# A change to a kernel

A Trainium2 kernel in Tile for eight cores. Each change is traced through the code before it is run; then its result is given, and at the end why.

## The inputs

From the reference program:

~~~python
kernel_name = 'mk_xattn_ffn_d1_seqx_r4_a4951e'
~~~

The reference program's inputs, by name, type and shape, before any split over the cores:

~~~text
x: bfloat16 [32, 112, 512]
ctx_512: bfloat16 [32, 375, 128]
L0_xattn_Wq: bfloat16 [512, 512]
L0_xattn_Wkv_expand: bfloat16 [1024, 128]
L0_xattn_Wout: bfloat16 [512, 512]
L0_ffn_gate_w: bfloat16 [8, 512]
L0_ffn_expert_fc1: bfloat16 [8, 352, 512]
L0_ffn_expert_fc2: bfloat16 [8, 352, 512]
L0_ffn_expert_proj: bfloat16 [8, 512, 352]
L0_ffn_shared_fc1: bfloat16 [1408, 512]
L0_ffn_shared_fc2: bfloat16 [1408, 512]
L0_ffn_shared_proj: bfloat16 [512, 1408]
L0_ffn_shared_gate_w: bfloat16 [1, 512]
~~~

## The kernel

This version passes the check below.

~~~python
import contextlib
import concourse.bass as bass
from concourse import mybir
from concourse.libnrt import PhysicalAddress, get_dma_mask_from_physical, logical_to_physical_core_id
BF = mybir.dt.bfloat16
F32 = mybir.dt.float32
U32 = mybir.dt.uint32
ACT = mybir.ActivationFunctionType
ALU = mybir.AluOpType
AX = mybir.AxisListType
CAP = 160
FULL = 448
NB = 4
S = 112
D8 = ("core_a", "core_b", "hbm")
def input_shard_spec():
    return {
        "x": (D8, None, None),
        "ctx_512": (D8, None, None),
        "L0_ffn_expert_fc1": (D8, None, None),
        "L0_ffn_expert_fc2": (D8, None, None),
        "L0_ffn_expert_proj": (None, D8, None),
        "L0_ffn_shared_fc1": (D8, None),
        "L0_ffn_shared_fc2": (D8, None),
        "L0_ffn_shared_proj": (D8, None),
    }
def kernel(tc, ins, outs):
    nc = tc.nc
    x, ctx = ins["x"], ins["ctx_512"]
    Wq, Wkv, Wout = ins["L0_xattn_Wq"], ins["L0_xattn_Wkv_expand"], ins["L0_xattn_Wout"]
    gw, sgw = ins["L0_ffn_gate_w"], ins["L0_ffn_shared_gate_w"]
    ef1, ef2, ep = ins["L0_ffn_expert_fc1"], ins["L0_ffn_expert_fc2"], ins["L0_ffn_expert_proj"]
    sf1, sf2, sp = ins["L0_ffn_shared_fc1"], ins["L0_ffn_shared_fc2"], ins["L0_ffn_shared_proj"]
    out = outs[0]
    xs_d = nc.dram_tensor("xs_d", [8 * FULL, 512], BF)
    o_d = nc.dram_tensor("o_d", [8 * FULL, 512], BF)
    cnt = [0]
    def evac(o, i):
        cnt[0] += 1
        if cnt[0] % 2:
            nc.scalar.copy(o, i)
        else:
            nc.vector.tensor_copy(o, i)
    with (
        tc.sbuf_pool(name="const", bufs=1) as cp,
        tc.sbuf_pool(name="wts", bufs=1) as wp,
        tc.psum_pool(name="ps", bufs=8) as pp,
        contextlib.ExitStack() as stack,
    ):
        def mmtile(shape, dt=F32):
            return pp.tile(shape, dt, name="mm", tag="mm", bufs=8)
        evA = wp.tile([128, 8, 2, 4, 176], BF, name="evA")
        evB = wp.tile([128, 8, 2, 4, 352], BF, name="evB")
        evC = wp.tile([128, 8, 4, 3, 2, 64], BF, name="evC")
        evD = wp.tile([128, 8, 11, 64], BF, name="evD")
        evL = wp.tile([128, 2, 4, 3, 128], BF, name="evL")
        ident = cp.tile([128, 128], BF, name="ident")
        ones = cp.tile([128, 128], BF, name="ones")
        triu = cp.tile([S, S], BF, name="triu")
        iota8 = cp.tile([S, 8], F32, name="iota8")
        iotaE = cp.tile([S, 8], F32, name="iotaE")
        xsb = cp.tile([S, NB, 512], BF, name="xsb")
        gwT = cp.tile([128, 4, 9], BF, name="gwT")
        oh = cp.tile([S, NB, 2, 8], F32, name="oh")
        msel = cp.tile([S, NB, 8], BF, name="msel")
        top = cp.tile([S, NB, 8], F32, name="top")
        tix = cp.tile([S, NB, 8], U32, name="tix")
        tixf = cp.tile([S, NB, 2], F32, name="tixf")
        lg = cp.tile([S, NB, 9], F32, name="lg")
        pos = cp.tile([S, NB, 8], F32, name="pos")
        jk = cp.tile([S, NB, 2, 8], F32, name="jk")
        slf = cp.tile([S, NB, 2], F32, name="slf")
        exw = cp.tile([S, NB, 8], F32, name="exw")
        es = cp.tile([S, NB, 1], F32, name="es")
        wts = cp.tile([S, NB, 2], F32, name="wts")
        sig = cp.tile([S, NB, 1], F32, name="sig")
        slot = cp.tile([S, NB, 2], U32, name="slot")
        halfc = cp.tile([S, 2], F32, name="halfc")
        nc.vector.memset(halfc[:], -0.5)
        def rstd_of(stat_in, n, pool, tag, bufs=1):
            st = pool.tile([S, n, 6], F32, name="st" + tag, bufs=bufs)
            mv = pool.tile([S, n, 2], F32, name="mv" + tag, bufs=bufs)
            rs = pool.tile([S, n, 1], F32, name="rs" + tag, bufs=bufs)
            for i in range(n):
                nc.vector.bn_stats(st[:, i, :], stat_in[i])
                nc.vector.bn_aggr(mv[:, i, :], st[:, i, :])
            nc.gpsimd.tensor_scalar_add(rs[:], mv[:, :, 1:2], 1e-5)
            nc.gpsimd.tensor_tensor(rs[:, :, 0], rs[:, :, 0], halfc[:, 0:n], ALU.pow)
            return mv, rs
        if True:
            stack2 = stack.enter_context(contextlib.ExitStack())
            ap = stack2.enter_context(tc.sbuf_pool(name="attn", bufs=1))
            ctxT = ap.tile([128, FULL], BF, name="ctxT")
            wkT = ap.tile([128, 1024], BF, name="wkT")
            woT = ap.tile([128, 4, 512], BF, name="woT")
            qT = ap.tile([128, 4, FULL], BF, name="qT")
            kT = ap.tile([128, 4, FULL], BF, name="kT")
            vv = ap.tile([S, NB, 16, 33], BF, name="vv")
            E = ap.tile([128, 16, S], BF, name="E")
            mask4 = ap.tile([S, 1, S], BF, name="mask4")
            Mt = [ap.tile([S, 128], BF, name="Mt%d" % b) for b in range(NB)]
            mp = stack.enter_context(tc.sbuf_pool(name="mid", bufs=1, side="right", reuse_waits="tile"))
            wq2 = mp.tile([128, 2, 4, 512], BF, name="wq2", tag="tx")
            xnT = mp.tile([128, 4, FULL], BF, name="xnT", tag="txn")
            rawB = mp.tile([88, 2, 4, 512], BF, name="rawB", tag="ths", padded_shape=[128, 2, 4, 616])
            wor = mp.tile([128, 4, 512], BF, name="wor", tag="two")
            sp_ = stack2.enter_context(tc.sbuf_pool(name="start", bufs=1))
            stack.enter_context(tc.manual_schedule())
            def raw(shape, name):
                return sp_.tile(shape, BF, name=name)
            wqr, wqT = wq2[:, 0], wq2[:, 1]
            ctxr = raw([S, NB, 128], "ctxr")
            wkr = raw([128, 8, 128], "wkr")
            xns = [sp_.tile([S, 512], BF, name="xn", tag="xn", bufs=4) for b in range(NB)]
            rawA = raw([88, 2, 2, 512], "rawA")
            mnA = raw([128, 2, 4, 176], "mnA")
            gr = sp_.tile([S, 512], BF, name="gr", tag="xn", bufs=4)
            rawC = raw([128, 4, 352], "rawC")
            rawD = raw([128, 4, 128], "rawD")
            rawE = raw([64, 8, 48], "rawE")
            rawF = raw([64, 3, 8, 16], "rawF")
            mnB = raw([128, 2, 4, 352], "mnB")
            mnC = raw([128, 4, 3, 2, 64], "mnC")
            mnD = raw([128, 11, 64], "mnD")
            xv = x[:, :, :].rearrange("b p c -> p b c")
            nc.sync.dma_start(out=xsb[:, 0:2], in_=xv[:, 0:2])
            wqv = Wq[:, :].rearrange("(k p) c -> p k c", p=128)
            nc.scalar.dma_start(out=wqr[:, :, 0:256], in_=wqv[:, :, 0:256])
            nc.scalar.dma_start(out=wqr[:, :, 256:512], in_=wqv[:, :, 256:512])
            nc.sync.dma_start(out=xsb[:, 2:4], in_=xv[:, 2:4])
            nc.scalar.dma_start(out=wkr[:], in_=Wkv[:, :].rearrange("(k p) c -> p k c", p=128))
            nc.sync.dma_start(out=ctxr[:], in_=ctx[:, 0:S, :].rearrange("b p c -> p b c"))
            nc.sync.dma_start(out=rawA[:, 0], in_=sf1[:, :].rearrange("(k p) c -> p k c", p=88))
            nc.sync.dma_start(out=rawA[:, 1], in_=sf2[:, :].rearrange("(k p) c -> p k c", p=88))
            for f, wsrc in enumerate((ef1, ef2)):
                nc.sync.dma_start(out=rawB[:, f], in_=wsrc[0, :, :].rearrange("(k p) c -> p k c", p=88))
            nc.sync.dma_start(out=wor[:], in_=Wout[:, :].rearrange("(k p) c -> p k c", p=128))
            for e2 in range(2):
                nc.sync.dma_start(out=rawC[64 * e2:64 * e2 + 64],
                                  in_=ep[:, :, :].rearrange("(a t) c f -> t c a f", t=2)[e2])
            spv = sp[:, :].rearrange("c (r f) -> c r f", r=8)
            nc.sync.dma_start(out=rawD[0:64], in_=spv[:, 0:4, 0:128])
            nc.sync.dma_start(out=rawD[64:128], in_=spv[:, 4:8, 0:128])
            nc.sync.dma_start(out=rawE[:], in_=spv[:, :, 128:176])
            nc.sync.dma_start(out=gr[0:8, :], in_=gw[:, :])
            nc.sync.dma_start(out=gr[8:9, :], in_=sgw[:, :])
            nc.vector.memset(ones[:], 1.0)
            nc.gpsimd.affine_select(out=ident[:], in_=ones[:], pattern=[[-1, 128]], compare_op=ALU.is_equal,
                                    fill=0.0, base=0, channel_multiplier=1)
            wt = mmtile([128, 512])
            for _ in range(32):
                nc.tensor.matmul(wt[:, 0:128], ones[:], ones[:], start=True, stop=True)
            nc.vector.memset(mnD[:], 0.0)
            nc.vector.memset(mask4[:], 0.0)
            nc.vector.memset(E[:], 0.0)
            nc.vector.memset(vv[:, :, :, 32:33], 1.0)
            nc.gpsimd.affine_select(out=mask4[:], in_=mask4[:], pattern=[[0, 1], [-1, S]], compare_op=ALU.is_ge,
                                    fill=-1e30, base=0, channel_multiplier=1)
            cc_block = contextlib.ExitStack()
            cc = cc_block.enter_context(tc.collective(replica_groups=[list(range(8))],
                                                      shared_outs=[evA[:], evB[:], evC[:], evD[:]], sems=4))
            def send(i, ev, o, m):
                cc.remote_dma_broadcast_einops(o, m, remote_sem=cc.sems[i], repeat="R p f -> S p R f")
                cc.wait_inc(cc.sems[i], 16, acquire=[ev[:]])
            for p in range(2):
                mv, rs = rstd_of([xsb[:, 2 * p, :], xsb[:, 2 * p + 1, :]], 2, sp_, "1_%d" % p)
                for i in range(2):
                    b = 2 * p + i
                    nc.vector.tensor_scalar(xns[b][:], xsb[:, b, :], mv[:, i, 0:1], rs[:, i, :], ALU.subtract, ALU.mult)
            for b in range(NB):
                nc.gpsimd.tensor_copy(Mt[b][:, 0:S], mask4[:, 0, :])
            nc.gpsimd.affine_select(out=E[:], in_=E[:], pattern=[[0, 16], [-1, S]], compare_op=ALU.not_equal,
                                    fill=1.0, base=0, channel_multiplier=1)
            nc.gpsimd.affine_select(out=E[:], in_=E[:], pattern=[[-1, 16], [0, S]], compare_op=ALU.not_equal,
                                    fill=1.0, base=-S, channel_multiplier=1)
            def tr_half(src, dst, h, copy):
                t = mmtile([128, 1024], BF)
                for c2 in range(2):
                    cc_ = h * 2 + c2
                    for k in range(4):
                        o = c2 * 512 + k * 128
                        nc.tensor.transpose(t[:, o:o + 128], src[:, k, cc_ * 128:cc_ * 128 + 128], ident[:])
                copy(dst[:, 2 * h:2 * h + 2, :].rearrange("p a b -> p (a b)"), t[:])
            for h in range(2):
                tr_half(wqr, wqT, h, nc.scalar.copy)
            t = mmtile([128, 1024], BF)
            for k in range(8):
                nc.tensor.transpose(t[:, k * 128:k * 128 + 128], wkr[:, k, :], ident[:])
            nc.scalar.copy(wkT[:], t[:])
            t = mmtile([128, 1024], BF)
            for b in range(NB):
                nc.tensor.transpose(t[:, b * S:b * S + S], ctxr[:, b, :], ident[0:S, 0:S])
            nc.scalar.copy(ctxT[:], t[:, 0:448])
            for f in range(2):
                t = mmtile([128, 1024], BF)
                for c in range(4):
                    for k in range(2):
                        o = c * 176 + k * 88
                        nc.tensor.transpose(t[:, o:o + 88], rawA[:, f, k, c * 128:c * 128 + 128], ident[0:88, 0:88])
                evac(mnA[:, f].rearrange("p a b -> p (a b)"), t[:, 0:704])
            send(0, evA, evA[:].rearrange("p r a b c -> p r (a b c)"), mnA[:].rearrange("p a b c -> p (a b c)"))
            for g in range(4):
                t = mmtile([128, 512])
                nc.tensor.matmul(t[:, 0:448], wkT[:, g * 128:g * 128 + 128], ctxT[:], start=True, stop=True)
                nc.vector.tensor_copy(kT[:, g, :], t[:, 0:448])
            for b in range(NB):
                t = mmtile([128, 1024], BF)
                for c in range(4):
                    nc.tensor.transpose(t[:, c * S:c * S + S], xns[b][:, c * 128:c * 128 + 128], ident[0:S, 0:S])
                nc.scalar.copy(xnT[:, :, b * S:(b + 1) * S], t[:, 0:448].rearrange("p (a q) -> p a q", a=4))
            for b in range(NB):
                t = mmtile([S, 512])
                nc.tensor.matmul(t[:], ctxT[:, b * S:b * S + S], wkT[:, 512:1024], start=True, stop=True)
                nc.vector.tensor_copy(vv[:, b, :, 0:32], t[:].rearrange("p (h d) -> p h d", h=16))
            for g in range(4):
                t = mmtile([128, 512])
                for c in range(4):
                    nc.tensor.matmul(t[:, 0:448], wqT[:, c, g * 128:g * 128 + 128], xnT[:, c, :], start=c == 0, stop=c == 3)
                nc.scalar.mul(qT[:, g, :], t[:, 0:448], 1.0 / (32.0 ** 0.5))
            nc.gpsimd.affine_select(out=triu[:], in_=ones[0:S, 0:S], pattern=[[1, S]], compare_op=ALU.is_gt,
                                    fill=0.0, base=0, channel_multiplier=-1)
            nc.gpsimd.iota(iota8[:], [[1, 8]], base=0, channel_multiplier=0, allow_small_or_imprecise_dtypes=True)
            nc.gpsimd.iota(iotaE[:], [[FULL, 8]], base=0, channel_multiplier=0, allow_small_or_imprecise_dtypes=True)
            nc.gpsimd.tensor_copy(rawF[:].rearrange("p l r i -> p r l i"), rawE[:].rearrange("p r (l i) -> p r l i", l=3))
            for k in range(2):
                nc.sync.dma_start(
                    out=xs_d[:, :].rearrange("(e r) c -> e r c", e=8)[:, 80 * k:80 * k + 80, :].rearrange("e p c -> p e c"),
                    in_=mnD[0:80].rearrange("p a b -> p (a b)")[:, 0:512].rearrange("p (o c) -> p o c", o=1).to_broadcast([80, 8, 512]))
            def fill_b(f, h):
                def go():
                    t = mmtile([128, 1024], BF)
                    for c2 in range(2):
                        c = h * 2 + c2
                        for k in range(4):
                            o = c2 * 352 + k * 88
                            nc.tensor.transpose(t[:, o:o + 88], rawB[:, f, k, c * 128:c * 128 + 128], ident[0:88, 0:88])
                    (nc.vector.tensor_copy if h else nc.scalar.copy)(mnB[:, f, 2 * h:2 * h + 2, :].rearrange("p a b -> p (a b)"), t[:, 0:704])
                    if f == 1 and h == 1:
                        send(1, evB, evB[:].rearrange("p r a b c -> p r (a b c)"), mnB[:].rearrange("p a b c -> p (a b c)"))
                return go
            def fill_c(h):
                def go():
                    t = mmtile([128, 1024], BF)
                    for a2_ in range(2):
                        a = h * 2 + a2_
                        for ch in range(3):
                            o = a2_ * 384 + ch * 128
                            b0 = (0, 128, 224)[ch]
                            nc.tensor.transpose(t[:, o:o + 128], rawC[:, a, b0:b0 + 128], ident[:])
                    nc.vector.tensor_copy(mnC[:, 2 * h:2 * h + 2].rearrange("p a b c d -> p (a b c d)"), t[:, 0:768])
                    nc.vector.memset(mnC[0:32, 2 * h:2 * h + 2, 2, :, :], 0.0)
                    if h == 1:
                        send(2, evC, evC[:].rearrange("p r a b c d -> p r (a b c d)"), mnC[:].rearrange("p a b c d -> p (a b c d)"))
                return go
            def fill_d():
                t = mmtile([128, 1024], BF)
                for j in range(4):
                    nc.tensor.transpose(t[:, j * 128:j * 128 + 128], rawD[:, j, :], ident[:])
                for l in range(3):
                    nc.tensor.transpose(t[:, 512 + l * 64:576 + l * 64], rawF[:, l].rearrange("p r i -> p (r i)"), ident[0:64, 0:64])
                tv = t[:, 0:512].rearrange("p (j h c) -> p j h c", j=4, h=2)
                nc.scalar.copy(mnD[:, 0:4, :], tv[:, :, 0, :])
                nc.scalar.copy(mnD[:, 4:8, :], tv[:, :, 1, :])
                nc.scalar.copy(mnD[:, 8:11, :], t[:, 512:704].rearrange("p (l c) -> p l c", l=3))
                send(3, evD, evD[:].rearrange("p r a b -> p r (a b)"), mnD[:].rearrange("p a b -> p (a b)"))
            def fill_g():
                t = mmtile([128, 1024], BF)
                for c in range(4):
                    nc.tensor.transpose(t[:, c * 16:c * 16 + 9], gr[0:9, c * 128:c * 128 + 128], ident[0:9, 0:9])
                nc.scalar.copy(gwT[:], t[:, 0:64].rearrange("p (c n) -> p c n", c=4)[:, :, 0:9])
            fills = [fill_b(0, 0), fill_b(0, 1), fill_b(1, 0), fill_b(1, 1), fill_c(0), fill_c(1), fill_d,
                     lambda: tr_half(wor, woT, 0, nc.scalar.copy), lambda: tr_half(wor, woT, 1, nc.vector.tensor_copy),
                     fill_g]
            def fill():
                if fills:
                    fills.pop(0)()
            a2 = stack2.enter_context(tc.sbuf_pool(name="att2", bufs=2))
            MTs, PTs, AOs, AOTs, nrm = {}, {}, {}, {}, {}
            def toks(b):
                return slice(b * S, (b + 1) * S)
            def st_a(b):
                for t2 in range(2):
                    sps = [mmtile([S, 512]) for jj in range(2)]
                    for jj in range(2):
                        nc.tensor.matmul(sps[jj][:, 0:448], ident[0:S, 0:S], mask4[:].to_broadcast([S, 4, S]),
                                         start=True, stop=False, skip_group_check=True)
                    for g in range(4):
                        for jj in range(2):
                            r = slice(32 * (2 * t2 + jj), 32 * (2 * t2 + jj) + 32)
                            nc.tensor.matmul(sps[jj][:, g * S:g * S + S], qT[r, g, toks(b)], kT[r, g, toks(b)],
                                             start=False, stop=g == 3, skip_group_check=True)
                    for jj in range(2):
                        c0 = S + 8 * t2 + 4 * jj
                        nc.vector.tensor_reduce(
                            out=Mt[b][:, c0:c0 + 4],
                            in_=sps[jj][:, 0:448].rearrange("p (g k) -> p g k", g=4),
                            axis=AX.X, op=ALU.max, negate=True)
            def st_bt(b):
                t = mmtile([128, 1024], BF)
                nc.tensor.transpose(t[:, 0:S], Mt[b][:], ident[0:S, 0:S])
                MTs[b] = a2.tile([128, S], BF, name="MT", bufs=3)
                nc.scalar.copy(MTs[b][:], t[:, 0:S])
            def st_be(b):
                PT = PTs[b] = a2.tile([S, 16, S], BF, name="PT", bufs=3)
                for t2 in range(2):
                    sps = [mmtile([S, 512]) for jj in range(2)]
                    for jj in range(2):
                        for g in range(4):
                            h = (2 * t2 + jj) * 4 + g
                            nc.tensor.matmul(sps[jj][:, g * S:g * S + S], E[:, h, :], MTs[b][:],
                                             start=g == 0, stop=False, skip_group_check=True)
                    for g in range(4):
                        for jj in range(2):
                            r = slice(32 * (2 * t2 + jj), 32 * (2 * t2 + jj) + 32)
                            nc.tensor.matmul(sps[jj][:, g * S:g * S + S], kT[r, g, toks(b)], qT[r, g, toks(b)],
                                             start=False, stop=g == 3, skip_group_check=True)
                    for jj in range(2):
                        j = 2 * t2 + jj
                        nc.scalar.activation(PT[:, 4 * j:4 * j + 4, :].rearrange("p g q -> p (g q)"),
                                             sps[jj][:, 0:448], ACT.Exp)
            def st_c(b):
                AO = AOs[b] = a2.tile([S, 16, 32], BF, name="AO", bufs=3)
                for hf in range(2):
                    t = mmtile([S, 512])
                    tv = t[:, 0:264].rearrange("p (h d) -> p h d", h=8)
                    for h8 in range(8):
                        h = hf * 8 + h8
                        hp = (h % 4) * 4 + h // 4
                        nc.tensor.matmul(tv[:, h8, :], PTs[b][:, hp, :], vv[:, b, h, :], start=True, stop=True,
                                         skip_group_check=True)
                    rc = a2.tile([S, 8, 1], F32, name="rc")
                    nc.vector.reciprocal(rc[:], tv[:, :, 32:33])
                    nc.vector.tensor_tensor(AO[:, hf * 8:hf * 8 + 8, :], tv[:, :, 0:32], rc[:].to_broadcast([S, 8, 32]), ALU.mult)
            def st_dt(b):
                t = mmtile([128, 1024], BF)
                for g in range(4):
                    nc.tensor.transpose(t[:, g * S:g * S + S], AOs[b][:, 4 * g:4 * g + 4, :], ident[0:S, 0:S])
                AOTs[b] = a2.tile([128, 4, S], BF, name="AOT")
                nc.scalar.copy(AOTs[b][:], t[:, 0:448].rearrange("p (a q) -> p a q", a=4))
            def st_dw(b):
                t = mmtile([S, 512])
                for g in range(4):
                    nc.tensor.matmul(t[:], AOTs[b][:, g, :], woT[:, g, :], start=g == 0, stop=g == 3)
                nc.vector.tensor_tensor(x2[:, b, :], t[:], xsb[:, b, :], ALU.add)
                mv, rs = rstd_of([x2[:, b, :]], 1, a2, "2_%d" % b, 1)
                nrm[b] = (mv, rs)
            def st_dn(b):
                mv, rs = nrm[b]
                nc.vector.tensor_scalar(xn2s[b], x2[:, b, :], mv[:, 0, 0:1], rs[:, 0, :], ALU.subtract, ALU.mult)
            def st_et(b):
                t = mmtile([128, 1024], BF)
                for c in range(4):
                    nc.tensor.transpose(t[:, c * S:c * S + S], xn2s[b][:, c * 128:c * 128 + 128], ident[0:S, 0:S])
                nc.scalar.copy(xn2T[:, :, toks(b)], t[:, 0:448].rearrange("p (a q) -> p a q", a=4))
            def st_er(b):
                t = mmtile([S, 512])
                for c in range(4):
                    nc.tensor.matmul(t[:, 0:9], xn2T[:, c, toks(b)], gwT[:, c, :], start=c == 0, stop=c == 3)
                nc.vector.tensor_copy(lg[:, b, :], t[:, 0:9])
                nc.vector.max(top[:, b, :], lg[:, b, 0:8])
                nc.vector.max_index(tix[:, b, :], top[:, b, :], lg[:, b, 0:8])
            scat = []
            def route_a(p):
                bs = slice(2 * p, 2 * p + 2)
                nc.vector.tensor_copy(tixf[:, bs, :], tix[:, bs, 0:2])
                for k in range(2):
                    nc.vector.tensor_tensor(oh[:, bs, k, :], tixf[:, bs, k:k + 1].to_broadcast([S, 2, 8]),
                                            iota8[:].rearrange("p (o e) -> p o e", o=1).to_broadcast([S, 2, 8]), ALU.is_equal)
                nc.vector.tensor_tensor(msel[:, bs, :], oh[:, bs, 0, :], oh[:, bs, 1, :], ALU.add)
            def route_b(p):
                bs = slice(2 * p, 2 * p + 2)
                t = mmtile([S, 512])
                for i in range(2):
                    b = 2 * p + i
                    for bb in range(b + 1):
                        nc.tensor.matmul(t[:, 8 * i:8 * i + 8], triu[:] if bb == b else ones[0:S, 0:S], msel[:, bb, :],
                                         start=bb == 0, stop=bb == b, skip_group_check=True)
                nc.vector.tensor_tensor(pos[:, bs, :], t[:, 0:16].rearrange("p (b e) -> p b e", b=2),
                                        iotaE[:].rearrange("p (o e) -> p o e", o=1).to_broadcast([S, 2, 8]), ALU.add)
                for k in range(2):
                    nc.vector.tensor_tensor(jk[:, bs, k, :], oh[:, bs, k, :], pos[:, bs, :], ALU.mult)
                nc.vector.tensor_reduce(out=slf[:, bs, :], in_=jk[:, bs], axis=AX.X, op=ALU.add)
                nc.vector.tensor_copy(slot[:, bs, :], slf[:, bs, :])
                for b in (2 * p, 2 * p + 1):
                    for k in range(2):
                        ins_ = nc.gpsimd.indirect_dma_start(out=xs_d[:, :], out_offset=bass.IndirectOffsetOnAxis(ap=slot[:, b, k:k + 1], axis=0),
                                                            in_=xn2s[b], in_offset=None)
                        ins_ = getattr(ins_, "ins", ins_)
                        for o_ in scat:
                            tc.declare_no_dep(ins_, o_, reason="the scatters write distinct rows")
                        scat.append(ins_)
            def left_fc():
                for f in range(2):
                    for c in range(4):
                        nc.gpsimd.tensor_copy(evL[:, f, c].rearrange("p l (r i) -> p r l i", r=8),
                                              evA[:, :, f, c, 128:176].rearrange("p r (l i) -> p r l i", l=3))
            def shared_fc(pool, j, th):
                n = th.stop - th.start
                ts = [mmtile([128, 512]) for f in range(2)]
                for f in range(2):
                    for c in range(4):
                        nc.tensor.matmul(ts[f][:, 0:n], evA[:, j, f, c, 0:128] if j < 8 else evL[:, f, c, j - 8, :], xn2T[:, c, th],
                                         start=c == 0, stop=c == 3)
                sl = pool.tile([128, 224], BF, name="sl", bufs=2)
                nc.scalar.activation(sl[:, 0:n], ts[0][:, 0:n], ACT.Silu)
                nc.vector.tensor_tensor(hs[:, j, th], ts[1][:, 0:n], sl[:, 0:n], ALU.mult)
            ALLT, H0, H1 = slice(0, 448), slice(0, 224), slice(224, 448)
            def S0(n=1):
                for _ in range(n):
                    shared_fc(a2, *sh.pop(0))
            sh = [(j, H0) for j in range(11)] + [(j, H1) for j in range(11)]
            st_a(0); fill(); st_a(1); fill(); st_bt(0); fill(); st_a(2); st_be(0); st_bt(1); fill(); st_a(3); st_be(1); st_bt(2); fill(); st_c(0)
            st_be(2); fill(); st_bt(3); st_c(1); fill(); st_be(3); st_dt(0); fill(); fill()
            x2 = mp.tile([S, NB, 512], F32, name="x2", tag="tx")
            xn2T = mp.tile([128, 4, FULL], BF, name="xn2T", tag="txn")
            hs = mp.tile([128, 11, FULL], BF, name="hs", tag="ths")
            xn2a = mp.tile([128, 4, 512], BF, name="xn2a", tag="two")
            xn2s = [xn2a[0:S, b, :] for b in range(NB)]
            st_dw(0); st_dt(1); st_c(2); st_dw(1); st_dn(0); st_c(3); st_dt(2); st_dn(1); st_et(0); fill(); st_dw(2); st_er(0); st_dt(3); st_et(1); st_dw(3); st_dn(2); st_er(1)
            route_a(0)
            while fills:
                fill()
            cc_block.close()
            left_fc()
            S0(); st_dn(3); S0(); route_b(0); st_et(2); S0(); st_er(2); st_et(3); S0(); st_er(3); route_a(1); S0(2); route_b(1)
            S0(12)
            stack2.close()
            fp = stack.enter_context(tc.sbuf_pool(name="ffn", bufs=2, reuse_waits="tile"))
            xs_v = xs_d[:, :].rearrange("(e r) c -> e r c", e=8)
            o_v = o_d[:, :].rearrange("(e r) c -> e r c", e=8)
            xg = [fp.tile([128, 4, 512], BF, name="xg%d" % i, bufs=1) for i in range(2)]
            xl = [fp.tile([128, 512], BF, name="xl%d" % i, bufs=1) for i in range(2)]
            for i in range(2):
                nc.sync.dma_start(out=xg[i][:], in_=xs_v[4 * i:4 * i + 4, 0:128, :].rearrange("e p c -> p e c"))
                for e in range(4):
                    nc.sync.dma_start(out=xl[i][32 * e:32 * e + 32, :], in_=xs_v[4 * i + e, 128:CAP, :])
            xlTs, xes, hes = {}, {}, {}
            def ex_l(i):
                xlTs[i] = fp.tile([128, 4, 128], BF, name="xlT")
                t = mmtile([128, 1024], BF)
                for c in range(4):
                    nc.tensor.transpose(t[:, c * 128:c * 128 + 128], xl[i][:, c * 128:c * 128 + 128], ident[:])
                nc.vector.tensor_copy(xlTs[i][:].rearrange("p a b -> p (a b)"), t[:, 0:512])
            def ex_x(e):
                t = mmtile([128, 1024], BF)
                for c in range(4):
                    nc.tensor.transpose(t[:, c * 128:c * 128 + 128], xg[e // 4][:, e % 4, c * 128:c * 128 + 128], ident[:])
                xe = xes[e] = fp.tile([128, 4, CAP], BF, name="xe", bufs=3)
                nc.vector.tensor_copy(xe[:, :, 0:128], t[:, 0:512].rearrange("p (a b) -> p a b", a=4))
                nc.gpsimd.tensor_copy(xe[:, :, 128:CAP], xlTs[e // 4][:, :, 32 * (e % 4):32 * (e % 4) + 32])
            def ex_f(e):
                ts = [mmtile([128, 512]) for f in range(2)]
                for f in range(2):
                    for ch in range(3):
                        b0 = (0, 128, 224)[ch]
                        for c in range(4):
                            nc.tensor.matmul(ts[f][:, ch * CAP:ch * CAP + CAP], evB[:, e, f, c, b0:b0 + 128], xes[e][:, c, :],
                                             start=c == 0, stop=c == 3, skip_group_check=True)
                sl = fp.tile([128, 3 * CAP], BF, name="sle")
                he = hes[e] = fp.tile([128, 3, CAP], BF, name="he", bufs=8)
                nc.scalar.activation(sl[:], ts[0][:, 0:3 * CAP], ACT.Silu)
                nc.vector.tensor_tensor(he[:].rearrange("p a b -> p (a b)"), ts[1][:, 0:3 * CAP], sl[:], ALU.mult)
            def ex_g(e):
                t = mmtile([128, 512])
                for ch in range(3):
                    nc.tensor.matmul(t[:], hes[e][:, ch, 0:128], evC[:, :, e // 2, ch, e % 2, :], start=ch == 0, stop=ch == 2)
                og = fp.tile([128, 512], BF, name="og", bufs=6)
                nc.scalar.copy(og[:], t[:])
                nc.sync.dma_start(out=o_d[e * FULL:e * FULL + 128, :], in_=og[:])
            def ex_gl(i):
                t = mmtile([128, 512])
                for ch in range(3):
                    for e4 in range(4):
                        e = 4 * i + e4
                        nc.tensor.matmul(t[32 * e4:32 * e4 + 32, :], hes[e][:, ch, 128:CAP], evC[:, :, e // 2, ch, e % 2, :],
                                         start=ch == 0, stop=ch == 2, skip_group_check=True)
                og = fp.tile([128, 512], BF, name="ogl")
                nc.vector.tensor_copy(og[:], t[:])
                for e4 in range(4):
                    nc.sync.dma_start(out=o_v[4 * i + e4, 128:CAP, :], in_=og[32 * e4:32 * e4 + 32, :])
            ex_l(0); ex_x(0); ex_x(1); ex_f(0); ex_x(2); ex_f(1); ex_g(0); ex_x(3); ex_f(2); ex_g(1)
            ex_l(1); ex_x(4); ex_f(3); ex_g(2); ex_x(5); ex_f(4); ex_g(3); ex_gl(0)
            ex_x(6); ex_f(5); ex_g(4); ex_x(7); ex_f(6); ex_g(5); ex_f(7); ex_g(6); ex_g(7); ex_gl(1)
            nc.vector.tensor_tensor(exw[:], top[:], top[:, :, 0:1].to_broadcast([S, NB, 8]), ALU.subtract)
            nc.scalar.activation(sig[:], lg[:, :, 8:9], ACT.Tanh, scale=0.5)
            nc.vector.tensor_scalar(sig[:], sig[:], 0.5, 0.5, ALU.mult, ALU.add)
            for j, th in sh:
                shared_fc(fp, j, th)
            nc.scalar.activation(exw[:], exw[:], ACT.Exp)
            nc.vector.tensor_reduce(out=es[:], in_=exw[:], axis=AX.X, op=ALU.add)
            nc.vector.reciprocal(es[:], es[:])
            nc.vector.tensor_tensor(wts[:], exw[:, :, 0:2], es[:].to_broadcast([S, NB, 2]), ALU.mult)
            evBf = evB[:].rearrange("p r a b c -> p (r a b c)")
            evO = [evBf[0:S, b * 4096:(b + 1) * 4096].rearrange("p (r c) -> p r c", r=8) for b in range(NB)]
            yo = fp.tile([S, NB, 512], BF, name="yo", bufs=1)
            ov = out[:, :, :].rearrange("(r b) p c -> b p r c", b=NB)
            with tc.collective(replica_groups=[list(range(8))], shared_outs=[evB[:]], sems=NB) as cc:
                gts = [[fp.tile([S, 512], BF, name="gt%d" % k, bufs=4) for k in range(2)] for b in range(NB)]
                for b in range(NB):
                    for k in range(2):
                        nc.gpsimd.indirect_dma_start(out=gts[b][k][:], out_offset=None, in_=o_d[:, :],
                                                     in_offset=bass.IndirectOffsetOnAxis(ap=slot[:, b, k:k + 1], axis=0))
                for b in range(NB):
                    t = mmtile([S, 512])
                    for j in range(11):
                        nc.tensor.matmul(t[:], hs[:, j, toks(b)], evD[:, :, j, :], start=j == 0, stop=j == 10)
                    nc.vector.scalar_tensor_tensor(x2[:, b, :], gts[b][0][:], wts[:, b, 0:1], x2[:, b, :], ALU.mult, ALU.add)
                    nc.vector.scalar_tensor_tensor(x2[:, b, :], gts[b][1][:], wts[:, b, 1:2], x2[:, b, :], ALU.mult, ALU.add)
                    nc.vector.scalar_tensor_tensor(yo[:, b, :], t[:], sig[:, b, :], x2[:, b, :], ALU.mult, ALU.add)
                for arm in tc.SwitchCoreId([mybir.EngineType.Pool, mybir.EngineType.SP], n=128):
                    rank = arm.logical % 8
                    phys = [logical_to_physical_core_id(arm.logical - rank + r, 0) for r in range(8)]
                    masks = [get_dma_mask_from_physical(phys[r], phys[0]) for r in range(8)]
                    if rank == 0:
                        cc.wait_entry_barrier(synchronizes=[evB[:]])
                        for b in range(NB):
                            nc.sync.dma_start(out=ov[b][:, 0, :], in_=yo[:, b, :])
                            cc.wait_inc(cc.sems[b], sum(m.bit_count() for m in masks[1:]), acquire=[evO[b]])
                            nc.sync.dma_start(out=ov[b][:, 1:8, :], in_=evO[b][:, 1:8, :])
                    else:
                        pa = PhysicalAddress.from_phys(phys[0], node_id=arm.node_id_4)
                        for b in range(NB):
                            cc.remote_dma(evO[b][:, rank, :], yo[:, b, :], remote_sem=cc.sems[b], pid=pa.pnc,
                                          routing_id=pa.rid, dma_engine_mask=masks[rank])
~~~

## The check

Each version is built for the chip and then run in the instruction-level simulator with its race detector on. The run must end, and the outputs must be finite and agree with the reference within bounds. A version can fail by a data race, a semaphore race, a deadlock, NaN or inf, wrong values, a read of memory that it has not written, or a refusal by the build. The simulator fills memory that was never written with NaN and refuses most reads of bytes that still belong to an earlier tile. Tile gives a tile its slot at its first write; tiles of one tag take their slots in the order in which the code first writes them, while other ready work may be reordered; a deadlock over slots is found when the kernel is built.

## Change 1, to the kernel above

~~~diff
--- before.py
+++ after.py
@@ -123,13 +123,13 @@
             mnC = raw([128, 4, 3, 2, 64], "mnC")
             mnD = raw([128, 11, 64], "mnD")
             xv = x[:, :, :].rearrange("b p c -> p b c")
+            wqv = Wq[:, :].rearrange("(k p) c -> p k c", p=128)
             nc.sync.dma_start(out=xsb[:, 0:2], in_=xv[:, 0:2])
-            wqv = Wq[:, :].rearrange("(k p) c -> p k c", p=128)
-            nc.scalar.dma_start(out=wqr[:, :, 0:256], in_=wqv[:, :, 0:256])
-            nc.scalar.dma_start(out=wqr[:, :, 256:512], in_=wqv[:, :, 256:512])
-            nc.sync.dma_start(out=xsb[:, 2:4], in_=xv[:, 2:4])
             nc.scalar.dma_start(out=wkr[:], in_=Wkv[:, :].rearrange("(k p) c -> p k c", p=128))
             nc.sync.dma_start(out=ctxr[:], in_=ctx[:, 0:S, :].rearrange("b p c -> p b c"))
+            nc.scalar.dma_start(out=wqr[:, :, 0:256], in_=wqv[:, :, 0:256])
+            nc.sync.dma_start(out=xsb[:, 2:4], in_=xv[:, 2:4])
+            nc.scalar.dma_start(out=wqr[:, :, 256:512], in_=wqv[:, :, 256:512])
             nc.sync.dma_start(out=rawA[:, 0], in_=sf1[:, :].rearrange("(k p) c -> p k c", p=88))
             nc.sync.dma_start(out=rawA[:, 1], in_=sf2[:, :].rearrange("(k p) c -> p k c", p=88))
             for f, wsrc in enumerate((ef1, ef2)):
@@ -181,8 +181,6 @@
                         o = c2 * 512 + k * 128
                         nc.tensor.transpose(t[:, o:o + 128], src[:, k, cc_ * 128:cc_ * 128 + 128], ident[:])
                 copy(dst[:, 2 * h:2 * h + 2, :].rearrange("p a b -> p (a b)"), t[:])
-            for h in range(2):
-                tr_half(wqr, wqT, h, nc.scalar.copy)
             t = mmtile([128, 1024], BF)
             for k in range(8):
                 nc.tensor.transpose(t[:, k * 128:k * 128 + 128], wkr[:, k, :], ident[:])
@@ -191,32 +189,38 @@
             for b in range(NB):
                 nc.tensor.transpose(t[:, b * S:b * S + S], ctxr[:, b, :], ident[0:S, 0:S])
             nc.scalar.copy(ctxT[:], t[:, 0:448])
-            for f in range(2):
-                t = mmtile([128, 1024], BF)
-                for c in range(4):
-                    for k in range(2):
-                        o = c * 176 + k * 88
-                        nc.tensor.transpose(t[:, o:o + 88], rawA[:, f, k, c * 128:c * 128 + 128], ident[0:88, 0:88])
-                evac(mnA[:, f].rearrange("p a b -> p (a b)"), t[:, 0:704])
-            send(0, evA, evA[:].rearrange("p r a b c -> p r (a b c)"), mnA[:].rearrange("p a b c -> p (a b c)"))
+            tr_half(wqr, wqT, 0, nc.scalar.copy)
+            tr_half(wqr, wqT, 1, nc.scalar.copy)
             for g in range(4):
                 t = mmtile([128, 512])
                 nc.tensor.matmul(t[:, 0:448], wkT[:, g * 128:g * 128 + 128], ctxT[:], start=True, stop=True)
                 nc.vector.tensor_copy(kT[:, g, :], t[:, 0:448])
-            for b in range(NB):
+            def xn_t(b):
                 t = mmtile([128, 1024], BF)
                 for c in range(4):
                     nc.tensor.transpose(t[:, c * S:c * S + S], xns[b][:, c * 128:c * 128 + 128], ident[0:S, 0:S])
                 nc.scalar.copy(xnT[:, :, b * S:(b + 1) * S], t[:, 0:448].rearrange("p (a q) -> p a q", a=4))
-            for b in range(NB):
+            xn_t(0)
+            xn_t(1)
+            for f in range(2):
+                t = mmtile([128, 1024], BF)
+                for c in range(4):
+                    for k in range(2):
+                        o = c * 176 + k * 88
+                        nc.tensor.transpose(t[:, o:o + 88], rawA[:, f, k, c * 128:c * 128 + 128], ident[0:88, 0:88])
+                (nc.vector.tensor_copy if f else nc.scalar.copy)(mnA[:, f].rearrange("p a b -> p (a b)"), t[:, 0:704])
+            send(0, evA, evA[:].rearrange("p r a b c -> p r (a b c)"), mnA[:].rearrange("p a b c -> p (a b c)"))
+            xn_t(2)
+            xn_t(3)
+            for g in range(4):
+                t = mmtile([128, 512])
+                for c in range(4):
+                    nc.tensor.matmul(t[:, 0:448], wqT[:, c, g * 128:g * 128 + 128], xnT[:, c, :], start=c == 0, stop=c == 3)
+                nc.scalar.mul(qT[:, g, :], t[:, 0:448], 1.0 / (32.0 ** 0.5))
+            def fill_v(b):
                 t = mmtile([S, 512])
                 nc.tensor.matmul(t[:], ctxT[:, b * S:b * S + S], wkT[:, 512:1024], start=True, stop=True)
-                nc.vector.tensor_copy(vv[:, b, :, 0:32], t[:].rearrange("p (h d) -> p h d", h=16))
-            for g in range(4):
-                t = mmtile([128, 512])
-                for c in range(4):
-                    nc.tensor.matmul(t[:, 0:448], wqT[:, c, g * 128:g * 128 + 128], xnT[:, c, :], start=c == 0, stop=c == 3)
-                nc.scalar.mul(qT[:, g, :], t[:, 0:448], 1.0 / (32.0 ** 0.5))
+                nc.scalar.copy(vv[:, b, :, 0:32], t[:].rearrange("p (h d) -> p h d", h=16))
             nc.gpsimd.affine_select(out=triu[:], in_=ones[0:S, 0:S], pattern=[[1, S]], compare_op=ALU.is_gt,
                                     fill=0.0, base=0, channel_multiplier=-1)
             nc.gpsimd.iota(iota8[:], [[1, 8]], base=0, channel_multiplier=0, allow_small_or_imprecise_dtypes=True)
@@ -234,7 +238,7 @@
                         for k in range(4):
                             o = c2 * 352 + k * 88
                             nc.tensor.transpose(t[:, o:o + 88], rawB[:, f, k, c * 128:c * 128 + 128], ident[0:88, 0:88])
-                    (nc.vector.tensor_copy if h else nc.scalar.copy)(mnB[:, f, 2 * h:2 * h + 2, :].rearrange("p a b -> p (a b)"), t[:, 0:704])
+                    nc.scalar.copy(mnB[:, f, 2 * h:2 * h + 2, :].rearrange("p a b -> p (a b)"), t[:, 0:704])
                     if f == 1 and h == 1:
                         send(1, evB, evB[:].rearrange("p r a b c -> p r (a b c)"), mnB[:].rearrange("p a b c -> p (a b c)"))
                 return go
@@ -268,9 +272,9 @@
                 for c in range(4):
                     nc.tensor.transpose(t[:, c * 16:c * 16 + 9], gr[0:9, c * 128:c * 128 + 128], ident[0:9, 0:9])
                 nc.scalar.copy(gwT[:], t[:, 0:64].rearrange("p (c n) -> p c n", c=4)[:, :, 0:9])
-            fills = [fill_b(0, 0), fill_b(0, 1), fill_b(1, 0), fill_b(1, 1), fill_c(0), fill_c(1), fill_d,
+            fills = [fill_b(0, 0), fill_b(0, 1), fill_b(1, 0), fill_b(1, 1),
                      lambda: tr_half(wor, woT, 0, nc.scalar.copy), lambda: tr_half(wor, woT, 1, nc.vector.tensor_copy),
-                     fill_g]
+                     fill_c(0), fill_c(1), fill_d, fill_g]
             def fill():
                 if fills:
                     fills.pop(0)()
@@ -409,19 +413,19 @@
                 for _ in range(n):
                     shared_fc(a2, *sh.pop(0))
             sh = [(j, H0) for j in range(11)] + [(j, H1) for j in range(11)]
-            st_a(0); fill(); st_a(1); fill(); st_bt(0); fill(); st_a(2); st_be(0); st_bt(1); fill(); st_a(3); st_be(1); st_bt(2); fill(); st_c(0)
-            st_be(2); fill(); st_bt(3); st_c(1); fill(); st_be(3); st_dt(0); fill(); fill()
+            st_a(0); fill(); fill_v(0); st_a(1); fill(); st_bt(0); fill_v(1); fill(); st_a(2); st_be(0); fill_v(2); st_bt(1); fill(); st_a(3); st_be(1)
+            st_c(0); fill(); fill_v(3); st_bt(2); st_dt(0); fill(); fill()
             x2 = mp.tile([S, NB, 512], F32, name="x2", tag="tx")
             xn2T = mp.tile([128, 4, FULL], BF, name="xn2T", tag="txn")
             hs = mp.tile([128, 11, FULL], BF, name="hs", tag="ths")
             xn2a = mp.tile([128, 4, 512], BF, name="xn2a", tag="two")
             xn2s = [xn2a[0:S, b, :] for b in range(NB)]
-            st_dw(0); st_dt(1); st_c(2); st_dw(1); st_dn(0); st_c(3); st_dt(2); st_dn(1); st_et(0); fill(); st_dw(2); st_er(0); st_dt(3); st_et(1); st_dw(3); st_dn(2); st_er(1)
+            st_be(2); st_dw(0); left_fc(); fill(); st_bt(3); st_c(1); st_dt(1); fill(); st_dn(0); st_be(3); st_dw(1); st_et(0); fill(); st_c(2); st_dt(2); st_dn(1); st_dw(2); st_et(1); st_er(0); st_c(3); st_dt(3)
+            st_dn(2); st_dw(3); st_er(1)
             route_a(0)
             while fills:
                 fill()
             cc_block.close()
-            left_fc()
             S0(); st_dn(3); S0(); route_b(0); st_et(2); S0(); st_er(2); st_et(3); S0(); st_er(3); route_a(1); S0(2); route_b(1)
             S0(12)
             stack2.close()
@@ -432,8 +436,7 @@
             xl = [fp.tile([128, 512], BF, name="xl%d" % i, bufs=1) for i in range(2)]
             for i in range(2):
                 nc.sync.dma_start(out=xg[i][:], in_=xs_v[4 * i:4 * i + 4, 0:128, :].rearrange("e p c -> p e c"))
-                for e in range(4):
-                    nc.sync.dma_start(out=xl[i][32 * e:32 * e + 32, :], in_=xs_v[4 * i + e, 128:CAP, :])
+                nc.sync.dma_start(out=xl[i][:].rearrange("(e r) c -> e r c", e=4), in_=xs_v[4 * i:4 * i + 4, 128:CAP, :])
             xlTs, xes, hes = {}, {}, {}
             def ex_l(i):
                 xlTs[i] = fp.tile([128, 4, 128], BF, name="xlT")
@@ -476,8 +479,7 @@
                                          start=ch == 0, stop=ch == 2, skip_group_check=True)
                 og = fp.tile([128, 512], BF, name="ogl")
                 nc.vector.tensor_copy(og[:], t[:])
-                for e4 in range(4):
-                    nc.sync.dma_start(out=o_v[4 * i + e4, 128:CAP, :], in_=og[32 * e4:32 * e4 + 32, :])
+                nc.sync.dma_start(out=o_v[4 * i:4 * i + 4, 128:CAP, :], in_=og[:].rearrange("(e r) c -> e r c", e=4))
             ex_l(0); ex_x(0); ex_x(1); ex_f(0); ex_x(2); ex_f(1); ex_g(0); ex_x(3); ex_f(2); ex_g(1)
             ex_l(1); ex_x(4); ex_f(3); ex_g(2); ex_x(5); ex_f(4); ex_g(3); ex_gl(0)
             ex_x(6); ex_f(5); ex_g(4); ex_x(7); ex_f(6); ex_g(5); ex_f(7); ex_g(6); ex_g(7); ex_gl(1)
~~~

### Trace

1. The diff in order.
 - Loads: `wkr`, `ctxr`, `xsb` and `wqr` change place on the sync and scalar queues. Same tiles and shapes.
 - Front half: wk and ctx transposes precede the two `tr_half(wqr, ...)`. The `rawA` block and `send(0, ...)` move between `xn_t(1)` and `xn_t(2)`. `xnT` becomes a function, the v projection becomes `fill_v(b)` on ScalarE, and qT comes before it. The PSUM tag "mm" is used throughout.
 - `fill_b`: all evacuation on ScalarE.
 - `fills`: the two `wor` halves move ahead of `fill_c`.
 - Schedule lines: new order of st_*; `left_fc()` moves inside the collective block.
 - `xl` load: four DMAs become one with `"(e r) c -> e r c"` on the SBUF side.
 - `ogl` store: the same form.

2. Loads. `wqv` is defined before its two uses. Both column halves of `wqr` are still written, before any `tr_half`. The tiles are distinct, so only arrival times change; Tile generates the semaphores. Closed.

3. Tag "xn": five tiles, `bufs=4`. `gr` is written first by `nc.sync.dma_start(out=gr[0:8, :], ...)`, then xns[0], [1], [2]; xns[3] finds all four slots held. Can it get one? `gr` releases only in `fill_g`, which is far downstream of xns[3] through qT; the first of the others to release is xns[0], in `xn_t(0)`. With slots taken from a free pool, xns[3] waits for the four xns[0] transposes. Do those wait on VectorE work queued behind xns[3]?
 PE order: wt (mm 1), wk (2), ctx (3), wq (4, 5), kT (6 to 9), `xn_t(0)` (10). Of these only the four kT tiles are evacuated by VectorE, behind xns[3]. Four of eight slots are stuck; the others are freed by ScalarE copies or, for wt, by having no reader. Tile 10 therefore gets a slot and the transposes run. In the earlier order five tiles were stuck (rawA f=1 and four kT), so the margin grew by one. No cycle.

4. Front-half reads. kT reads `wkT` and `ctxT`, both copied just above. qT reads `wqT` (both halves) and `xnT` after all four `xn_t`. `mnA` is complete (f=0 on ScalarE, f=1 on VectorE) before `send(0, ...)`. The choice of engines matches what `evac` gave for counts 1 and 2. Closed.

5. `fill_v(b)`: is each `vv[:, b]` written before `st_c(b)`? `fill_v(0)`, `(1)` and `(2)` stand on the first schedule line, before `st_c(0)`. `fill_v(3)` stands after `st_c(0)` and before `st_c(3)`. The ones column comes from `nc.vector.memset(vv[:, :, :, 32:33], 1.0)`. ScalarE reading fp32 PSUM and writing bf16 SBUF is legal. Its PSUM tile is 512 fp32, one bank. Closed.

6. Count of fills. After st_a(0): b(0,0). After st_a(1): b(0,1). After `fill_v(1)`: b(1,0). After st_bt(1): b(1,1), with `send(1, ...)`. After st_c(0): wo half 0. After st_dt(0): wo half 1, then c(0). After `left_fc()`: c(1), `send(2, ...)`. After st_dt(1): d, `send(3, ...)`. After st_et(0): g. That is ten for ten. `woT` is complete before `st_dw(0)`, and `gwT` before `st_er(0)`, which follows st_et(1). All four sends precede `cc_block.close()`.

7. Pool "mid" reuse. x2 ("tx") is first written in st_dw(0), after qT has read `wqT`. xn2T ("txn") is first written in st_et(0), after qT has read `xnT`. hs ("ths") follows the last `rawB` read at fill four. xn2a ("two") is first written in st_dn(0), after `wor` was last read at fill six. None waits on later code.

8. Pool "att2" reuse. MT, `bufs=3`: bt3 needs MT0, last read in be0. PT, 3: be3 needs PT0, read in c0. AO, 3: c3 needs AO0, read in dt0. AOT, default 2: dt2 needs AOT0, read in `st_dw(0)`; dt3 needs AOT1, read in `st_dw(1)`, which stands earlier on the same line. All releases are earlier in code.

9. Stage order per b. bt2 is before be2, bt3 before be3; a3 is before bt3. c1 follows be1, c2 follows be2, c3 follows be3. dw1 follows dt1, dw2 follows dt2, dw3 follows dt3. dn0, dn1, dn2 follow their dw; et0 and et1 follow their dn. `route_a(0)` follows er0 and er1, which write `tix`. dn3, et2, et3, er2 and er3 stay on the unchanged line. Closed.

10. `left_fc()` inside the collective. It reads `evA[:, :, f, c, 128:176]` on GpSimd, SBUF to SBUF, so legal. Who orders it after the remote writes? `cc.wait_inc(cc.sems[i], 16, acquire=[ev[:]])`, traced in `send(0, ...)` long before, names evA. The second collective shows the same shape: `acquire=[evO[b]]` and then a sync DMA reading evO inside the block. No later send targets evA. `evL` has its own memory and its reads come in `shared_fc` with j of 8 or more.
 Can it deadlock across cores? Each core issues its send 0 before its own `left_fc()`, and the data of send 0 comes only from local `rawA`. Sends 2 and 3 may queue behind it on GpSimd, but no core's evA needs them. The GpSimd half of `rstd_of` in st_dw(1) only waits a little longer. No cycle.

11. The combined `xl` DMA. Source `xs_v[4 * i:4 * i + 4, 128:CAP, :]` is (4, 32, 512); the destination view is (4, 32, 512). Partition 32e + r gets row r of expert 4i + e, just as the four separate DMAs did: e=0,r=0 to 0; e=2,r=5 to 69; e=3,r=31 to 127.
 Is the SBUF view legal? The Trainium skill, on DMA rules for kernel authors, warns that an SBUF-side pattern whose non-leading dim steps whole partitions builds but mis-addresses, since the DGE takes the partition from dim 0. As written, r is a non-leading dim stepping one partition, so the warning touches this line. Against it: the e step is exactly 32 partitions and r counts 32, so the two dims are one uniform run of 128 partitions, `[[row,128],[1,512]]`, unlike the page's `p k f` form where the order is swapped. A pattern folded before lowering has all partitions in dim 0. Whether that folding happens is not in the printed lines, so this stays open as a risk. In flat indexing the bytes are right either way.

12. The `ogl` store has the same view on its source: og partition 32·e4 + r to `o_v[4 * i + e4, 128 + r]`. Rows 128 to 159 of each expert are all covered, so the gather reads what it read before. Same open point as step 11. If the view were taken unfolded, rows of `xl` other than partitions 0, 32, 64 and 96 would stay unwritten and `ex_l(0)` would meet them first.

13. Weighing. Slots, stage order, fills and semaphores close. The riskiest access is the partition-split SBUF view of `xl`; what favours it is that (e r) is a uniform run of 128 partitions with matching shapes, and the separate-DMA mapping is reproduced element by element. The next is `left_fc()`, closed by the `acquire=[ev[:]]` line. The forecast is a pass, with the DMA view as the main reservation.

Verdict before the run: it passes the check (chance of passing: 64 in 100).

### Result

The version read memory that it had not written, or went out of bounds.

~~~text
concourse.bass_interp.WorkerFailure: Worker process crashed during simulation: 1 (exit code 1), 2 (exit code 1), 3 (exit code 1), 4 (exit code 1), 5 (exit code 1), 6 (exit code 1), 7 (exit code 1), 8 (exit code 1)
Worker 1 raised ValueError: xl0_1349: access pattern [[16384, 4], [1, 16384]] at element offset 0, with 2-byte elements, spans bytes [0, 32768) of each partition, counted from the tensor's first byte there, but the tensor's bytes there are [0, 1024). On trn2 a run past the end does not wrap into the next partition: it lands on whatever is allocated after the tensor in the same one. Keep the access inside the tensor, or allocate one tensor that covers the whole range
(The other workers' errors are in this exception's `raised`, and on stderr.)
~~~

## Trying a fix

Step 11 left this open: in `xl0`, 32 rows of 512 elements give the 16384 step, so `[[16384, 4], [1, 16384]]` keeps four partitions and runs 32768 bytes into a 1024-byte row. Step 12's `ogl` view repeats it. Each DMA needs its partitions in dim 0; one DMA per expert gives that.

~~~diff
--- before.py
+++ after.py
@@ -437,5 +437,6 @@
             for i in range(2):
                 nc.sync.dma_start(out=xg[i][:], in_=xs_v[4 * i:4 * i + 4, 0:128, :].rearrange("e p c -> p e c"))
-                nc.sync.dma_start(out=xl[i][:].rearrange("(e r) c -> e r c", e=4), in_=xs_v[4 * i:4 * i + 4, 128:CAP, :])
+                for e in range(4):
+                    nc.sync.dma_start(out=xl[i][32 * e:32 * e + 32, :], in_=xs_v[4 * i + e, 128:CAP, :])
             xlTs, xes, hes = {}, {}, {}
             def ex_l(i):
@@ -480,5 +481,6 @@
                 og = fp.tile([128, 512], BF, name="ogl")
                 nc.vector.tensor_copy(og[:], t[:])
-                nc.sync.dma_start(out=o_v[4 * i:4 * i + 4, 128:CAP, :], in_=og[:].rearrange("(e r) c -> e r c", e=4))
+                for e4 in range(4):
+                    nc.sync.dma_start(out=o_v[4 * i + e4, 128:CAP, :], in_=og[32 * e4:32 * e4 + 32, :])
             ex_l(0); ex_x(0); ex_x(1); ex_f(0); ex_x(2); ex_f(1); ex_g(0); ex_x(3); ex_f(2); ex_g(1)
             ex_l(1); ex_x(4); ex_f(3); ex_g(2); ex_x(5); ex_f(4); ex_g(3); ex_gl(0)
~~~

Each SBUF side is now 32 partitions of 512 elements, 1024 bytes per partition, and the four slices cover all 128 partitions on both the load and the store. No tile or byte count changes. The remaining risk is a fault the stop hid, chiefly `left_fc()` reading `evA` before `cc_block.close()` or the new stage order; the counts of fills and slots hold, so a pass is likely. Chance of passing: 87 in 100.

The patched version passed the check.

The run confirms both patched accesses and shows no fault hidden behind the refusal; it was not run on a chip. It gives up one part of the change, the merging of four DMAs into one for the `xl` load and the `ogl` store. The new stage order and the early `left_fc()` stay. The store's hunk was not tested alone, so its need is not proven by a run.

## Why change 1 failed

The rule that decides the case is that an SBUF operand of a DMA takes its partition from dim 0 only, and every later step applies inside that partition's row. The message states its consequence, and the Trainium skill's DMA page gives the rule. Before the change, each slice `xl[i][32 * e:32 * e + 32, :]` kept the partition as dim 0.

A chip would be harmed: the same page has measured on trn2 that such a pattern builds, runs and puts data in unrelated SBUF bytes.

The trace in hindsight. Step 11 found the line and cited the warning that decides it, then set it aside: "the two dims are one uniform run of 128 partitions", and "In flat indexing the bytes are right either way". It let a possible fold of e and r outweigh the warning. The pattern in the message shows that this fold did not take place: dim 0 is still e, with a count of 4 and a step of 32 rows. The fold went the other way, r with c. The Trainium skill's SBUF page also says that the chip does not follow flat partition indexing in a later dim, so "right either way" holds only in an indexing that the chip does not use.

Step 12 carried the open point to the store, and its account of unwritten rows was incomplete: in each of the four partitions, 32768 - 1024 = 31744 bytes of the run lie past the tensor's row. Nor would `ex_l(0)` meet the fault first, since the check refuses the `xl` DMA itself. Step 13 then forecast a pass over an open risk.

The patched version passes with the rest of the change in place, so the run agrees with what steps 3 to 10 concluded on slots, stage order, fills and `left_fc()`.

To carry over. When a change merges several DMAs by splitting the partition axis of an SBUF tile, as in `"(e r) c -> e r c"`, work out which partitions dim 0 alone names, and check that the bytes that the later dims cover fit in one partition's row of the tile; a uniform flat run of rows does not make the view legal.
